# Retimed pipeline start-up and tail: in-place output slots, a third Q bank, and earlier PE and ACT warm-up

A Trainium2 kernel in raw Bass, reviewed for correctness before it was run.

## The reference

~~~python
import numpy as np
import jax
import jax.numpy as jnp
def _softmax(x, axis=-1):
    return jax.nn.softmax(x, axis=axis)
def _gelu(x):
    return jax.nn.gelu(x, approximate=True)
def _silu(x):
    return jax.nn.silu(x)
def _sigmoid(x):
    return jax.nn.sigmoid(x)
def _layernorm(x, axis=-1, eps=1e-05):
    m = jnp.mean(x, axis=axis, keepdims=True)
    v = jnp.var(x, axis=axis, keepdims=True)
    return (x - m) / jnp.sqrt(v + eps)
def _scatter_add(tgt, idx, src, axis=0):
    return tgt.at[idx].add(src)
def _segment_sum(src, seg, n):
    return jax.ops.segment_sum(src, seg, n)
kernel_name = 'mk_cond_resid_d2_seqx_r2_80887e'
def setup_inputs(seed: int=0):
    np.random.seed(seed)
    _w = jnp.asarray
    def _rec_inputs():
        import jax
        import jax.numpy as jnp
        _rk = jax.random.key(seed)
        x = 0.5 + 0.2887 * jax.random.normal(jax.random.fold_in(_rk, 1), (2, 2048, 512), jnp.float32)
        _lenS = 2048 - jax.random.randint(jax.random.fold_in(_rk, 7), (2,), 0, max(1, 2048 // 4) + 1, jnp.int32)
        _lenS2 = 2048 - jax.random.randint(jax.random.fold_in(_rk, 8), (2,), 0, max(1, 2048 // 4) + 1, jnp.int32)
        condB_zX = jax.random.uniform(jax.random.fold_in(_rk, 11), (2,), jnp.float32, 0.0, 0.983423)
        condB_zY = jax.random.uniform(jax.random.fold_in(_rk, 12), (2,), jnp.float32, 0.0, 0.979075)
        condB_zR = jax.random.uniform(jax.random.fold_in(_rk, 13), (2,), jnp.float32, 0.0, 0.9968)
        itok_B_0_2 = jax.random.randint(jax.random.fold_in(_rk, 14), (2,), 0, 3, jnp.int32)
        return (x, condB_zX, condB_zY, condB_zR, itok_B_0_2)
    x, condB_zX, condB_zY, condB_zR, itok_B_0_2 = _rec_inputs()
    def _L0_cond_setup():
        import jax, jax.numpy as jnp
        import numpy as np
        key = jax.random.key(seed)
        k1, k2, k3, k4 = jax.random.split(key, 4)
        B, H, W = (64, 512, 512)
        return {'y': jax.random.uniform(k1, (B, H, W), dtype=jnp.float32), 'zX': jax.random.uniform(k2, (B, 1), dtype=jnp.float32), 'zY': jax.random.uniform(k3, (B, 1), dtype=jnp.float32), 'zR': jax.random.uniform(k4, (B, 1), dtype=jnp.float32), 'dx': 1, 'dy': 1}
    _L0_cond_all = _L0_cond_setup()
    _L0_cond_in = {k: v for k, v in _L0_cond_all.items() if k in ()}
    del _L0_cond_all
    def _L1_cond_setup():
        import jax, jax.numpy as jnp
        import numpy as np
        NEG_INF = -1e+30
        key = jax.random.key(seed)
        k1, k2, k3, k4, k5 = jax.random.split(key, 5)
        B, S, D, A = (16, 512, 512, 128)
        hidden = jax.random.normal(k1, (B, S, D), dtype=jnp.float32)
        W1 = jax.random.normal(k2, (D, A), dtype=jnp.float32) / np.sqrt(D)
        b1 = jax.random.normal(k3, (A,), dtype=jnp.float32) * 0.01
        v = jax.random.normal(k4, (A,), dtype=jnp.float32) / np.sqrt(A)
        prompt_type_ids = jax.random.randint(k5, (B,), 0, 3, dtype=jnp.int32)
        return {'hidden': hidden, 'W1': W1, 'b1': b1, 'v': v, 'prompt_type_ids': prompt_type_ids}
    _L1_cond_all = _L1_cond_setup()
    _L1_cond_in = {k: v for k, v in _L1_cond_all.items() if k in ('W1', 'b1', 'v')}
    del _L1_cond_all
    return {'x': x, 'condB_zX': condB_zX, 'condB_zY': condB_zY, 'condB_zR': condB_zR, 'itok_B_0_2': itok_B_0_2, 'L1_cond_W1': _L1_cond_in['W1'], 'L1_cond_b1': _L1_cond_in['b1'], 'L1_cond_v': _L1_cond_in['v']}
def reference(x, condB_zX, condB_zY, condB_zR, itok_B_0_2, L1_cond_W1, L1_cond_b1, L1_cond_v):
    import jax
    import jax.numpy as jnp
    def _L0_cond_ref(y, zX, zY, zR, dx, dy):
        import jax, jax.numpy as jnp
        import numpy as np
        yp_x = jnp.pad(y, ((0, 0), (0, 0), (1, 1)), mode='reflect')
        lap_x = (yp_x[:, :, :-2] - 2.0 * y + yp_x[:, :, 2:]) / (dx * dx)
        yp_y = jnp.pad(y, ((0, 0), (1, 1), (0, 0)), mode='reflect')
        lap_y = (yp_y[:, :-2, :] - 2.0 * y + yp_y[:, 2:, :]) / (dy * dy)
        du_dt = zX[:, :, None] * lap_x + zY[:, :, None] * lap_y + zR[:, :, None] * y * (1.0 - y)
        return du_dt
    def _L1_cond_ref(hidden, W1, b1, v, prompt_type_ids):
        import jax, jax.numpy as jnp
        import numpy as np
        NEG_INF = -1e+30
        B, S, D = hidden.shape
        attn_in = jnp.tanh(jnp.einsum('bsd,da->bsa', hidden, W1) + b1)
        scores = jnp.einsum('bsa,a->bs', attn_in, v)
        idx = jnp.arange(S)
        j = idx[:, None]
        l = idx[None, :]
        prefix_m = l <= j
        postfix_m = l >= j
        cloze_m = l != j
        pt = prompt_type_ids[:, None, None]
        mask = jnp.where(pt == 0, prefix_m[None], jnp.where(pt == 1, postfix_m[None], cloze_m[None]))
        masked_scores = jnp.where(mask, scores[:, None, :], NEG_INF)
        p = jax.nn.softmax(masked_scores, axis=-1)
        cnt = jnp.sum(mask, axis=-1).astype(hidden.dtype)
        pooled = jnp.einsum('bjl,bld->bjd', p, hidden) / cnt[..., None]
        return pooled
    x = x + _L0_cond_ref(x, condB_zX[:, None], condB_zY[:, None], condB_zR[:, None], 1, 1)
    x = x + _L1_cond_ref(x, L1_cond_W1, L1_cond_b1, L1_cond_v, itok_B_0_2)
    return x
_drawn_inputs = setup_inputs
def setup_inputs(seed=0):
    import zlib
    import numpy as np
    out = dict(_drawn_inputs(seed))
    spreads = {}
    factors = {}
    for name, (base, spread) in spreads.items():
        noise = np.random.default_rng([zlib.crc32(name.encode()), seed]).standard_normal(out[name].shape)
        drawn = base * np.exp(spread * noise) if base else spread * noise
        out[name] = jnp.asarray(drawn.astype(out[name].dtype))
    for name, factor in factors.items():
        out[name] = (out[name] * factor).astype(out[name].dtype)
    return out
~~~

## The kernel before

This version passed the check below.

~~~python
from contextlib import ExitStack
import concourse.bass as bass
from concourse import mybir
NB = 2
S = 2048
D = 512
A = 128
P = 128
GB = 4
T = GB * P
NBLK = S // P
NG = S // T
TOT = NB * NBLK
GROUPS = NB * NG
DC = D // P
BIG = 1.0e30
V_MAX = 20.0
CLAMP = 80.0
XS = 4
LS = 4
XP = 2
OS = 4
RS = 5
TAIL = GB * (GROUPS - 3)
LAG = 4
def build(nc, x, zX, zY, zR, itok, W1, b1, v, out):
    f32, i32 = mybir.dt.float32, mybir.dt.int32
    ALU, ACT = mybir.AluOpType, mybir.ActivationFunctionType
    ctx = ExitStack()
    with ctx:
        def sb(name, shape, dt=f32):
            return ctx.enter_context(nc.sbuf_tensor(name, shape, dt))
        def pb(name):
            return ctx.enter_context(nc.psum_tensor(name, [P, 512], f32))
        def sem(name):
            return ctx.enter_context(nc.semaphore(name))
        xin = sb("xin", [P, XS, 2, D])
        xs = sb("xs", [P, 2, 2, D + 2])
        lr = sb("lr", [P, 2, 2, D])
        loc = sb("loc", [P, LS, 2, D])
        x1T = sb("x1T", [P, RS, DC, T])
        G = sb("G", [P, RS, DC, T])
        hT = sb("hT", [A, T])
        srow = sb("srow", [P, S])
        outs = sb("outs", [P, OS, D])
        ident = sb("ident", [P, P])
        tri = sb("tri", [P, NB, P])
        bT = sb("bT", [P, DC, 2 * TOT])
        W1s = sb("W1s", [P, DC, A])
        b1s = sb("b1s", [A, 1])
        vs = sb("vs", [A, 1])
        vrep = sb("vrep", [A, P])
        z = sb("z", [P, 3, NB])
        ti = sb("ti", [P, NB], i32)
        allow = sb("allow", [P, 3, NB])
        pen = sb("pen", [P, 3, NB])
        cslope = sb("cslope", [P, NB])
        cbase = sb("cbase", [P, NB])
        nzR = sb("nzR", [P, NB])
        cdia = sb("cdia", [P, NB])
        L_r = sb("L_r", [P, T + 1])
        ab = sb("ab", [P, 2, T])
        one = sb("one", [P, 1])
        cnt = sb("cnt", [P, NBLK])
        fac = sb("fac", [P, TOT])
        pooled = sb("pooled", [P, 2, D])
        vabs = sb("vabs", [A, 1])
        fast = sb("fast", [P, NB])
        fasti = sb("fasti", [P, NB], i32)
        mF = sb("mF", [P, S + 1])
        mB = sb("mB", [P, S + 1])
        LF = sb("LF", [P, S + 1])
        LB = sb("LB", [P, S + 1])
        w3 = sb("w3", [P, 3, T])
        rden = sb("rden", [P, T])
        tf = rden[:, 0:NB]
        t = rden[:, 8:8 + 3 * NB].rearrange("p (k n) -> p k n", k=3)
        cnti = rden[:, 32:32 + NBLK].bitcast(i32)
        dec = sb("dec", [P, T])
        brow = dec[0:2 * TOT, :]
        wgt = sb("wgt", [P, T])
        offd = wgt[:, 0:P]
        back = L_r
        carry = sb("carry", [P, DC])
        xps = [pb(f"xps{k}") for k in range(XP)]
        xbk = [pb(f"xbk{k}") for k in range(2)]
        qbk = [pb(f"qbk{k}") for k in range(2)]
        hps = pb("hps")
        def x1_bank(j):
            return (xbk + xps)[j % 4] if j >= TAIL else xbk[j % 2]
        lps = pb("lps")
        s_x = [sem(f"s_x_slot{k}") for k in range(XS)]
        s_v1 = sem("s_v1"); s_fast = sem("s_fast"); s_cnt = sem("s_cnt"); s_L = sem("s_L"); s_Lc = sem("s_Lc"); s_fac = sem("s_fac")
        s_bkQ = sem("s_bkQ"); s_pl = sem("s_pl")
        s_small = sem("s_small"); s_ti = sem("s_ti"); s_brow = sem("s_brow"); s_w = sem("s_w")
        s_pool = sem("s_pool")
        s_con = sem("s_con")
        s_tri = sem("s_tri"); s_bt = sem("s_bt"); s_vrep = sem("s_vrep"); s_bT = sem("s_bT")
        s_xs = sem("s_xs"); s_pad = sem("s_pad"); s_lr = [sem("s_lr_even"), sem("s_lr_odd")]; s_sq = sem("s_sq"); s_loc = sem("s_loc")
        s_A = sem("s_A"); s_xT = sem("s_xT"); s_fix = sem("s_fix")
        s_h = sem("s_h"); s_hT = sem("s_hT"); s_s = sem("s_s"); s_srow = sem("s_srow")
        s_G = sem("s_G"); s_bkx = sem("s_bkx"); s_o = sem("s_o")
        s_store = [sem(f"s_store{k}") for k in range(OS)]
        s_dve = sem("s_dve")
        s_dp = [sem(f"s_dp{n}") for n in range(NB)]
        s_dg = [sem(f"s_dg{n}") for n in range(NB)]
        s_arg = [sem(f"s_arg{n}") for n in range(NB)]
        s_exp = [sem(f"s_exp{n}") for n in range(NB)]
        s_garg = [sem(f"s_garg{n}") for n in range(NB)]
        s_gexp = [sem(f"s_gexp{n}") for n in range(NB)]
        block = ctx.enter_context(nc.Block())
        def small(eng, k, zz):
            eng.dma_start(z[:, k, :], zz.rearrange("(a n) -> a n", a=1).to_broadcast([P, NB])).then_inc(s_small, 16)
        @block.sync
        def _(sp):
            def load(p):
                if p >= XS:
                    sp.wait_ge(s_sq, p - XS + 1)
                    sp.wait_ge(s_xs, p - XS + 1)
                    sp.wait_ge(s_A, 2 * (p - XS + 1))
                n, h = divmod(p, NBLK // 2)
                src = x[n, h * 2 * P:(h + 1) * 2 * P, :].rearrange("(k p) d -> p k d", p=P)
                sp.dma_start(xin[:, p % XS, :, :], src).then_inc(s_x[p % XS], 16)
            def store(j):
                if j < 0:
                    return
                n, b = divmod(j, NBLK)
                sp.wait_ge(s_o, j + 1)
                sp.dma_start(out[n, b * P:(b + 1) * P, :], outs[:, j % OS, :]).then_inc(s_store[j % OS], 16)
            load(0)
            small(sp, 1, zY)
            for p in range(1, XS):
                load(p)
            sp.dma_start(W1s[:, :, :], W1.rearrange("(c p) a -> p c a", p=P)).then_inc(s_w, 16)
            sp.dma_start(b1s[:, :], b1.rearrange("(p a) -> p a", a=1)).then_inc(s_w, 16)
            sp.dma_start(vs[:, :], v.rearrange("(p a) -> p a", a=1)).then_inc(s_w, 16)
            sp.dma_start(ti[:, :], itok.rearrange("(a n) -> a n", a=1).to_broadcast([P, NB])).then_inc(s_ti, 16)
            rows = x.rearrange("n s d -> (n s) d")
            sp.dma_start(brow[1:TOT, :], rows[P - 1:NB * S - 1:P, :]).then_inc(s_brow, 16)
            sp.dma_start(brow[TOT:2 * TOT - 1, :], rows[P:NB * S:P, :]).then_inc(s_brow, 16)
            sp.wait_ge(s_brow, 32)
            for n in range(NB):
                above, below = n * NBLK, TOT + (n + 1) * NBLK - 1
                sp.dma_start(brow[above:above + 1, :], x[n, 1:2, :]).then_inc(s_brow, 16)
                sp.dma_start(brow[below:below + 1, :], x[n, S - 2:S - 1, :]).then_inc(s_brow, 16)
            for k in range(1, GROUPS - 1):
                j = GB * (k - 1 - LAG)
                load(2 * k + 2)
                store(j)
                store(j + 1)
                load(2 * k + 3)
                store(j + 2)
                store(j + 3)
            for j in range(GB * (GROUPS - 2 - LAG), TOT):
                store(j)
            for k in range(OS):
                sp.wait_ge(s_store[k], 16 * (TOT // OS))
        def x_there(eng, p):
            eng.wait_ge(s_x[p % XS], 16 * (p // XS + 1))
        def add_shifted(eng, p):
            w = xs[:, p % 2]
            eng.tensor_tensor(lr[:, p % 2, :, :], w[:, :, 0:D], w[:, :, 2:D + 2], ALU.add).then_inc(s_lr[p % 2], 1)
        @block.scalar
        def _(act):
            small(act, 0, zX)
            small(act, 2, zR)
            act.wait_ge(s_small, 48)
            def scale_square(p):
                src = xin[:, p % XS, :, :]
                x_there(act, p)
                if p >= 2:
                    act.wait_ge(s_lr[p % 2], p // 2)
                nc.scalar.activation(xs[:, p % 2, :, 1:D + 1], src, ACT.Copy, scale=z[:, 0, p // (NBLK // 2):p // (NBLK // 2) + 1]).then_inc(s_xs, 1)
                if p >= LS:
                    act.wait_ge(s_A, 2 * (p - LS + 1))
                nc.scalar.activation(loc[:, p % LS, :, :], src, ACT.Square).then_inc(s_sq, 1)
            def keep_x1T(i):
                k, b = divmod(i, GB)
                act.wait_ge(s_A, i + 1)
                if k >= RS:
                    act.wait_ge(s_bkx, GB * (k - RS + 1))
                nc.scalar.activation(x1T[:, k % RS, :, b * P:(b + 1) * P],
                                     xps[i % XP][:, :].rearrange("p (c t) -> p c t", c=DC), ACT.Copy).then_inc(s_xT, 1)
            def tanh(k):
                act.wait_ge(s_h, k + 1)
                if k >= 1:
                    act.wait_ge(s_s, k)
                if k == 0:
                    act.wait_ge(s_w, 48)
                nc.scalar.activation(hT[:, :], hps[:, :], ACT.Tanh, bias=b1s[:, 0:1]).then_inc(s_hT, 1)
            def keep_scores(k):
                act.wait_ge(s_s, k + 1)
                if k >= NG:
                    act.wait_ge(s_G, DC * (k - NG + 1))
                nc.scalar.activation(srow[:, (k % NG) * T:(k % NG + 1) * T], hps[:, :], ACT.Copy).then_inc(s_srow, 1)
            def exp_general(k):
                n, g = divmod(k, NG)
                if g < NG - 1:
                    return
                step = [0]
                def exp(tile):
                    step[0] += 1
                    act.wait_ge(s_garg[n], step[0])
                    nc.scalar.activation(tile, tile, ACT.Exp).then_inc(s_gexp[n], 1)
                with act.If(short[n] == 0):
                    for _ in range(NG):
                        exp(ab[:, :, :])
                    for _ in range(NG):
                        exp(ab[:, :, :])
                        exp(w3[:, :, :])
                with act.Else():
                    act.nop()
            def exp_prefix(k):
                n, g = divmod(k, NG)
                with act.If(short[n] != 0):
                    act.wait_ge(s_arg[n], g + 1)
                    nc.scalar.activation(ab[:, k % 2, :], ab[:, k % 2, :], ACT.Exp).then_inc(s_exp[n], 1)
                with act.Else():
                    act.nop()
            def scale_pooled(j):
                act.wait_ge(s_bkQ, j + 1)
                if j % GB == 0:
                    act.wait_ge(s_fac, j // GB + 1)
                if j >= 2:
                    act.wait_ge(s_o, j - 1)
                nc.scalar.activation(pooled[:, j % 2, :], qbk[j % 2][:, :], ACT.Copy, scale=fac[:, j:j + 1]).then_inc(s_pl, 1)
            scale_square(0)
            scale_square(1)
            for k in range(GROUPS + 1):
                j = GB * (k - LAG)
                more = k < GROUPS
                if more:
                    keep_x1T(GB * k)
                if k + 1 < GROUPS:
                    scale_square(2 * k + 2)
                if more:
                    keep_x1T(GB * k + 1)
                if k + 1 < GROUPS:
                    scale_square(2 * k + 3)
                if k >= 1:
                    tanh(k - 1)
                if more:
                    keep_x1T(GB * k + 2)
                if k == 1:
                    act.wait_ge(s_fast, 1)
                    short = [act.value_load(fasti[0:1, n:n + 1]) for n in range(NB)]
                if k >= 1:
                    keep_scores(k - 1)
                    exp_general(k - 1)
                early = k >= LAG and k % NG != 0
                if early:
                    scale_pooled(j)
                if more and k < LAG:
                    keep_x1T(GB * k + 3)
                if k >= 1:
                    exp_prefix(k - 1)
                if k >= LAG and not early:
                    scale_pooled(j)
                if k >= LAG:
                    scale_pooled(j + 1)
                if more and k >= LAG:
                    keep_x1T(GB * k + 3)
                if k >= LAG:
                    scale_pooled(j + 2)
                    scale_pooled(j + 3)
            for j in range(GB * (GROUPS + 1 - LAG), TOT):
                scale_pooled(j)
        @block.gpsimd
        def _(pool):
            seq = [0]
            def link(ins):
                seq[0] += 1
                ins.then_inc(s_pool, 1)
                pool.wait_ge(s_pool, seq[0])
            def reflect(p):
                pool.wait_ge(s_xs, p + 1)
                w = xs[:, p % 2]
                pool.tensor_copy(w[:, :, 0:1], w[:, :, 2:3]).then_inc(s_pad, 1)
                pool.tensor_copy(w[:, :, D + 1:D + 2], w[:, :, D - 1:D]).then_inc(s_pad, 1)
                if p % 2 == 1:
                    pool.wait_ge(s_pad, 2 * (p + 1))
                    if p >= 2:
                        pool.wait_ge(s_loc, p - 1)
                    add_shifted(pool, p)
            link(pool.memset(ident[:, :], 0.0))
            link(pool.affine_select(out=ident[:, :], in_=ident[:, :], compare_op=ALU.not_equal, fill=1.0, base=0,
                                    pattern=[[-1, P]], channel_multiplier=1))
            link(pool.memset(offd, 0.0))
            for side in (1, -1):
                link(pool.affine_select(out=offd, in_=offd, compare_op=ALU.not_equal, fill=1.0, base=side,
                                        pattern=[[-1, P]], channel_multiplier=1))
            pool.nop().then_inc(s_con, 1)
            reflect(0)
            pool.memset(one[:, :], 1.0).then_inc(s_cnt, 1)
            link(pool.iota(cnti[:, :], pattern=[[P, NBLK]], base=1, channel_multiplier=1))
            pool.tensor_copy(cnt[:, :], cnti[:, :]).then_inc(s_cnt, 1)
            for p in range(1, TOT // 2):
                reflect(p)
        @block.vector
        def _(dve):
            vec = nc.vector
            def chain(s):
                seq = [0]
                def link(ins):
                    seq[0] += 1
                    ins.then_inc(s, 1)
                    dve.wait_ge(s, seq[0])
                return link
            link = chain(s_dve)
            plink = [chain(s) for s in s_dp]
            glink = [chain(s) for s in s_dg]
            dve.wait_ge(s_small, 48)
            link(vec.tensor_tensor(cdia[:, :], z[:, 0, :], z[:, 1, :], ALU.add))
            link(vec.scalar_tensor_tensor(out=cdia[:, :], in0=cdia[:, :], scalar=-2.0, in1=z[:, 2, :], op0=ALU.mult, op1=ALU.add))
            link(vec.tensor_scalar(cdia[:, :], cdia[:, :], 1.0, None, ALU.add))
            link(vec.tensor_scalar(nzR[:, :], z[:, 2, :], -1.0, None, ALU.mult))
            dve.wait_ge(s_con, 1)
            for n in range(NB):
                link(vec.tensor_scalar(tri[:, n, :], ident[:, :], cdia[:, n:n + 1], None, ALU.mult))
                vec.scalar_tensor_tensor(out=tri[:, n, :], in0=offd, scalar=z[:, 1, n:n + 1], in1=tri[:, n, :],
                                         op0=ALU.mult, op1=ALU.add).then_inc(s_tri, 1)
            dve.wait_ge(s_tri, NB)
            def left_right(p):
                dve.wait_ge(s_pad, 2 * (p + 1))
                if p >= 2:
                    dve.wait_ge(s_loc, p - 1)
                add_shifted(vec, p)
            def local(p):
                n = p // (NBLK // 2)
                dve.wait_ge(s_lr[p % 2], p // 2 + 1)
                dve.wait_ge(s_sq, p + 1)
                to = loc[:, p % LS, :, :]
                vec.scalar_tensor_tensor(out=to, in0=to, scalar=nzR[:, n:n + 1], in1=lr[:, p % 2, :, :],
                                         op0=ALU.mult, op1=ALU.add).then_inc(s_loc, 1)
            def borders(k):
                n, g = divmod(k, NG)
                dve.wait_ge(s_xT, GB * (k + 1))
                if k == 0:
                    dve.wait_ge(s_bT, NB)
                w = x1T[:, k % RS, :, :].rearrange("p c (b t) -> p c b t", b=GB)
                for side, col in ((0, 0), (TOT, P - 1)):
                    at = side + GB * k
                    edge = w[:, :, :, col:col + 1].rearrange("p c b t -> p c (b t)")
                    vec.tensor_tensor(edge, edge, bT[:, :, at:at + GB], ALU.add).then_inc(s_fix, 1)
            def constants():
                dve.wait_ge(s_w, 48)
                vec.tensor_scalar(vrep[:, :], ident[:, :], 0.0, vs[:, 0:1], ALU.mult, ALU.add).then_inc(s_vrep, 1)
                vec.scalar_tensor_tensor(out=vabs[:, :], in0=vs[:, :], scalar=-1.0, in1=vs[:, :], op0=ALU.mult, op1=ALU.max).then_inc(s_vrep, 1)
                dve.wait_ge(s_bt, 1)
                border = lps[:, 0:DC * 2 * TOT].rearrange("p (c r) -> p c r", c=2 * DC)
                scaled = bT.rearrange("p c (s r) -> p (c s) r", s=2)
                for n in range(NB):
                    rows = slice(NBLK * n, NBLK * (n + 1))
                    vec.tensor_scalar(scaled[:, :, rows], border[:, :, rows], z[:, 1, n:n + 1], None, ALU.mult).then_inc(s_bT, 1)
            def flags():
                dve.wait_ge(s_ti, 16)
                dve.wait_ge(s_cnt, 2)
                link(vec.tensor_copy(tf[:, :], ti[:, :]))
                link(vec.tensor_scalar(t[:, 0, :], tf[:, :], 0.0, None, ALU.is_equal))
                link(vec.tensor_scalar(t[:, 1, :], tf[:, :], 1.0, None, ALU.is_equal))
                link(vec.tensor_tensor(t[:, 2, :], t[:, 0, :], t[:, 1, :], ALU.add))
                link(vec.tensor_scalar(t[:, 2, :], t[:, 2, :], -1.0, 1.0, ALU.mult, ALU.add))
                for k, flag in enumerate((1, 0, 2)):
                    link(vec.tensor_scalar(allow[:, k, :], t[:, flag, :], -1.0, 1.0, ALU.mult, ALU.add))
                link(vec.tensor_scalar(pen[:, :, :], allow[:, :, :], BIG, -BIG, ALU.mult, ALU.add))
                link(vec.tensor_tensor(cslope[:, :], t[:, 0, :], t[:, 1, :], ALU.subtract))
                link(vec.tensor_scalar(cbase[:, :], t[:, 1, :], float(S + 1), None, ALU.mult))
                link(vec.scalar_tensor_tensor(out=cbase[:, :], in0=t[:, 2, :], scalar=float(S - 1), in1=cbase[:, :],
                                              op0=ALU.mult, op1=ALU.add))
                dve.wait_ge(s_v1, 1)
                link(vec.tensor_scalar(fast[:, :], t[:, 0, :], 0.0, None, ALU.mult))
                link(vec.tensor_scalar(fast[:, :], fast[:, :], lps[:, 511:512], V_MAX, ALU.add, ALU.is_le))
                link(vec.tensor_tensor(fast[:, :], fast[:, :], t[:, 0, :], ALU.mult))
                vec.tensor_copy(fasti[:, :], fast[:, :]).then_inc(s_fast, 1)
                dve.wait_ge(s_fast, 1)
            def slot_free(k):
                if k >= RS:
                    dve.wait_ge(s_bkQ, GB * (k - RS + 1))
            def over_chunks(row):
                return row.rearrange("p (o t) -> p o t", o=1).to_broadcast([P, DC, T])
            def prefix_rho(k):
                n, g = divmod(k, NG)
                lk = plink[n]
                o = g * T
                dve.wait_ge(s_srow, k + 1)
                rho = ab[:, k % 2, :]
                if g == 0:
                    lk(vec.memset(rho[:, 0:1], 0.0))
                    vec.tensor_tensor(rho[:, 1:T], srow[:, 0:T - 1], srow[:, 1:T], ALU.subtract).then_inc(s_arg[n], 1)
                else:
                    vec.tensor_tensor(rho, srow[:, o - 1:o + T - 1], srow[:, o:o + T], ALU.subtract).then_inc(s_arg[n], 1)
            def prefix_L(k):
                n, g = divmod(k, NG)
                lk = plink[n]
                dve.wait_ge(s_exp[n], g + 1)
                if k >= 1:
                    dve.wait_ge(s_Lc, k)
                if g == 0:
                    dve.wait_ge(s_cnt, 2)
                    lk(vec.memset(L_r[:, 0:1], 0.0))
                else:
                    lk(vec.tensor_copy(L_r[:, 0:1], L_r[:, T:T + 1]))
                vec.tensor_tensor_scan(L_r[:, 1:T + 1], ab[:, k % 2, :], one[:, 0:1].to_broadcast([P, T]), L_r[:, 0:1],
                                       ALU.mult, ALU.add).then_inc(s_L, 1)
            def prefix_scan(k):
                n, g = divmod(k, NG)
                prefix_L(k)
                slot_free(k)
                dve.wait_ge(s_fix, 2 * (k + 1))
                for c in range(DC):
                    start = 0.0 if g == 0 else G[:, (k - 1) % RS, c, T - 1:T]
                    vec.tensor_tensor_scan(G[:, k % RS, c, :], ab[:, k % 2, :], x1T[:, k % RS, c, :], start,
                                           ALU.mult, ALU.add).then_inc(s_G, 1)
                dve.wait_ge(s_L, k + 1)
                dve.wait_ge(s_G, DC * (k + 1))
            def prefix_factor(k):
                n, g = divmod(k, NG)
                lk = plink[n]
                f = fac[:, GB * k:GB * (k + 1)]
                dve.wait_ge(s_Lc, k + 1)
                lk(vec.tensor_tensor(f, lps[:, 0:GB], cnt[:, GB * g:GB * (g + 1)], ALU.mult))
                vec.reciprocal(f, f).then_inc(s_fac, 1)
                dve.wait_ge(s_fac, k + 1)
            def general(k):
                n = k // NG
                lk = glink[n]
                step = [0]
                def exp(ins):
                    step[0] += 1
                    ins.then_inc(s_garg[n], 1)
                    dve.wait_ge(s_gexp[n], step[0])
                dve.wait_ge(s_srow, k + 1)
                dve.wait_ge(s_cnt, 2)
                dve.wait_ge(s_fix, 2 * (k + 1))
                dve.wait_ge(s_Lc, k)
                slot_free(k)
                for col, val in ((mF[:, 0:1], -BIG), (mB[:, S:S + 1], -BIG), (LF[:, 0:1], 0.0), (LB[:, S:S + 1], 0.0)):
                    lk(vec.memset(col, val))
                unit = one[:, 0:1].to_broadcast([P, T])
                lk(vec.tensor_tensor_scan(mF[:, 1:S + 1], srow[:, :], srow[:, :], mF[:, 0:1], ALU.max, ALU.max))
                lk(vec.tensor_tensor_scan(mB[:, 0:S][:, ::-1], srow[:, ::-1], srow[:, ::-1], mB[:, S:S + 1], ALU.max, ALU.max))
                for g in range(NG):
                    o, slot = g * T, (NG * n + g) % RS
                    lk(vec.tensor_tensor(ab[:, 0, :], mF[:, o:o + T], mF[:, o + 1:o + T + 1], ALU.subtract))
                    exp(vec.tensor_tensor(ab[:, 1, :], srow[:, o:o + T], mF[:, o + 1:o + T + 1], ALU.subtract))
                    lk(vec.tensor_tensor_scan(LF[:, o + 1:o + T + 1], ab[:, 0, :], ab[:, 1, :], LF[:, o:o + 1], ALU.mult, ALU.add))
                    lk(vec.tensor_tensor(G[:, slot, :, :], x1T[:, slot, :, :], over_chunks(ab[:, 1, :]), ALU.mult))
                    for c in range(DC):
                        row = G[:, slot, c, :]
                        start = 0.0 if g == 0 else G[:, (NG * n + g - 1) % RS, c, T - 1:T]
                        lk(vec.tensor_tensor_scan(row, ab[:, 0, :], row, start, ALU.mult, ALU.add))
                for g in reversed(range(NG)):
                    o, slot = g * T, (NG * n + g) % RS
                    lk(vec.tensor_tensor(ab[:, 0, :], mB[:, o + 1:o + T + 1], mB[:, o:o + T], ALU.subtract))
                    exp(vec.tensor_tensor(ab[:, 1, :], srow[:, o:o + T], mB[:, o:o + T], ALU.subtract))
                    lk(vec.tensor_tensor_scan(LB[:, o:o + T][:, ::-1], ab[:, 0, ::-1], ab[:, 1, ::-1], LB[:, o + T:o + T + 1],
                                              ALU.mult, ALU.add))
                    src = (mF[:, o:o + T], mB[:, o + 1:o + T + 1], srow[:, o:o + T])
                    lk(vec.tensor_scalar(rden[:, :], src[0], pen[:, 0, n:n + 1], None, ALU.add))
                    for q in (1, 2):
                        lk(vec.scalar_tensor_tensor(out=rden[:, :], in0=src[q], scalar=pen[:, q, n:n + 1], in1=rden[:, :],
                                                    op0=ALU.add, op1=ALU.max))
                    for q in range(3):
                        lk(vec.tensor_tensor(w3[:, q, :], src[q], rden[:, :], ALU.subtract))
                    exp(vec.tensor_scalar(w3[:, :, :], w3[:, :, :], CLAMP, None, ALU.min))
                    for q in range(3):
                        lk(vec.tensor_scalar(w3[:, q, :], w3[:, q, :], allow[:, q, n:n + 1], None, ALU.mult))
                    lk(vec.tensor_tensor(dec[:, :], w3[:, 0, :], LF[:, o:o + T], ALU.mult))
                    lk(vec.tensor_tensor(wgt[:, :], w3[:, 1, :], LB[:, o + 1:o + T + 1], ALU.mult))
                    lk(vec.tensor_tensor(dec[:, :], dec[:, :], wgt[:, :], ALU.add))
                    lk(vec.tensor_tensor(dec[:, :], dec[:, :], w3[:, 2, :], ALU.add))
                    lk(vec.tensor_tensor_scan(rden[:, :], unit, unit, float(o), ALU.mult, ALU.add))
                    lk(vec.tensor_scalar(wgt[:, :], rden[:, :], cslope[:, n:n + 1], cbase[:, n:n + 1], ALU.mult, ALU.add))
                    lk(vec.tensor_tensor(dec[:, :], dec[:, :], wgt[:, :], ALU.mult))
                    lk(vec.reciprocal(rden[:, :], dec[:, :]))
                    for q in range(3):
                        lk(vec.tensor_tensor(w3[:, q, :], w3[:, q, :], rden[:, :], ALU.mult))
                    for c in range(DC):
                        row, x1row = G[:, slot, c, :], x1T[:, slot, c, :]
                        if g == NG - 1:
                            lk(vec.memset(back[:, T:T + 1], 0.0))
                        else:
                            lk(vec.tensor_copy(back[:, T:T + 1], carry[:, c:c + 1]))
                        lk(vec.tensor_tensor(back[:, 0:T], x1row, ab[:, 1, :], ALU.mult))
                        lk(vec.tensor_tensor_scan(back[:, 0:T][:, ::-1], ab[:, 0, ::-1], back[:, 0:T][:, ::-1], back[:, T:T + 1],
                                                  ALU.mult, ALU.add))
                        lk(vec.tensor_copy(carry[:, c:c + 1], back[:, 0:1]))
                        lk(vec.tensor_tensor(wgt[:, 1:T], w3[:, 0, 1:T], row[:, 0:T - 1], ALU.mult))
                        if g == 0:
                            lk(vec.memset(wgt[:, 0:1], 0.0))
                        else:
                            before = G[:, (NG * n + g - 1) % RS, c, T - 1:T]
                            lk(vec.tensor_tensor(wgt[:, 0:1], w3[:, 0, 0:1], before, ALU.mult))
                        lk(vec.tensor_tensor(dec[:, :], w3[:, 1, :], back[:, 1:T + 1], ALU.mult))
                        lk(vec.tensor_tensor(row, w3[:, 2, :], x1row, ALU.mult))
                        lk(vec.tensor_tensor(row, row, wgt[:, :], ALU.add))
                        lk(vec.tensor_tensor(row, row, dec[:, :], ALU.add))
                vec.memset(carry[:, 0:1], 0.0).then_inc(s_G, NG * DC)
                dve.wait_ge(s_G, DC * (k + 1))
            def branch(*steps):
                n = steps[0][0] // NG
                same = [step for step in steps if step[0] // NG == n]
                with dve.If(short[n] != 0):
                    for k, short_path, _ in same:
                        short_path(k)
                with dve.Else():
                    for k, _, other in same:
                        other(k)
                if len(same) < len(steps):
                    branch(*steps[len(same):])
            def no_L(k):
                if k >= 1:
                    dve.wait_ge(s_Lc, k)
                vec.memset(L_r[0:1, :], 1.0).then_inc(s_L, 1)
                dve.wait_ge(s_L, k + 1)
            def scan_general(k):
                if k % NG == NG - 1:
                    general(k)
                else:
                    dve.nop()
            def one_factor(k):
                dve.wait_ge(s_Lc, k + 1)
                vec.memset(fac[:, GB * k:GB * (k + 1)], 1.0).then_inc(s_fac, 1)
            def output(j):
                dve.wait_ge(s_pl, j + 1)
                dve.wait_ge(s_bkx, j + 1)
                if j >= OS:
                    dve.wait_ge(s_store[j % OS], 16 * (j // OS))
                vec.tensor_tensor(outs[:, j % OS, :], pooled[:, j % 2, :], x1_bank(j)[:, :], ALU.add).then_inc(s_o, 1)
            left_right(0)
            local(0)
            local(1)
            constants()
            for k in range(GROUPS + 1):
                j = GB * (k - LAG)
                if k >= 1:
                    borders(k - 1)
                if k >= 2:
                    branch((k - 2, prefix_scan, no_L))
                if k + 1 < GROUPS:
                    left_right(2 * k + 2)
                    local(2 * k + 2)
                    if k == 0:
                        local(3)
                        flags()
                        short = [dve.value_load(fasti[0:1, n:n + 1]) for n in range(NB)]
                if k >= 2:
                    branch((k - 2, prefix_factor, one_factor), (k - 1, prefix_rho, scan_general))
                elif k == 1:
                    branch((0, prefix_rho, scan_general))
                if k >= LAG:
                    output(j)
                    output(j + 1)
                if 1 <= k < GROUPS - 1:
                    local(2 * k + 3)
                if k >= LAG:
                    output(j + 2)
                    output(j + 3)
            for j in range(GB * (GROUPS + 1 - LAG), TOT):
                if j == GB * (GROUPS + 1 - LAG) + 1:
                    branch((GROUPS - 1, prefix_scan, no_L))
                if j == TOT - GB:
                    branch((GROUPS - 1, prefix_factor, one_factor))
                output(j)
        @block.tensor
        def _(pe):
            mm = nc.tensor.matmul
            def stencil(i):
                n = i // NBLK
                p = i // 2
                ps = xps[i % XP]
                x_there(pe, p)
                pe.wait_ge(s_loc, p + 1)
                if i >= XP:
                    pe.wait_ge(s_xT, i - XP + 1)
                for c in range(DC):
                    to = ps[:, c * P:(c + 1) * P]
                    mm(to, xin[:, p % XS, i % 2, c * P:(c + 1) * P], tri[:, n, :], start=True, stop=False)
                    last = mm(to, loc[:, p % LS, i % 2, c * P:(c + 1) * P], ident[:, :], is_transpose=True, start=False, stop=True)
                last.then_inc(s_A, 1)
            def w1_product(k):
                pe.wait_ge(s_fix, 2 * (k + 1))
                if k >= 1:
                    pe.wait_ge(s_srow, k)
                else:
                    pe.wait_ge(s_w, 48)
                for c in range(DC):
                    last = mm(hps[:, :], W1s[:, c, :], x1T[:, k % RS, c, :], start=(c == 0), stop=(c == DC - 1))
                last.then_inc(s_h, 1)
            def scores(k):
                pe.wait_ge(s_hT, k + 1)
                mm(hps[:, :], vrep[:, :], hT[:, :], start=True, stop=True).then_inc(s_s, 1)
            def turn_L(k):
                pe.wait_ge(s_L, k + 1)
                if k >= 1:
                    pe.wait_ge(s_fac, k)
                else:
                    pe.wait_ge(s_fast, 1)
                for b in range(GB):
                    last = nc.tensor.transpose(lps[:, b:b + 1], L_r[0:1, 1 + b * P:1 + (b + 1) * P], ident[0:1, 0:1])
                last.then_inc(s_Lc, 1)
            def back_x1(j):
                k, b = divmod(j, GB)
                if TAIL <= j < TAIL + 4:
                    pe.wait_ge(s_xT, TOT)
                    pe.wait_ge(s_o, TAIL)
                elif j >= TAIL:
                    pe.wait_ge(s_o, j - 3)
                elif j >= 2:
                    pe.wait_ge(s_o, j - 1)
                for c in range(DC):
                    last = nc.tensor.transpose(x1_bank(j)[:, c * P:(c + 1) * P], x1T[:, k % RS, c, b * P:(b + 1) * P], ident[:, :])
                last.then_inc(s_bkx, 1)
            def back_Q(j):
                k, b = divmod(j, GB)
                pe.wait_ge(s_G, DC * (k + 1))
                if j >= 2:
                    pe.wait_ge(s_pl, j - 1)
                for c in range(DC):
                    last = nc.tensor.transpose(qbk[j % 2][:, c * P:(c + 1) * P], G[:, k % RS, c, b * P:(b + 1) * P], ident[:, :])
                last.then_inc(s_bkQ, 1)
            pe.wait_ge(s_con, 1)
            pe.wait_ge(s_tri, NB)
            for k in range(GROUPS + 1):
                j = GB * (k - LAG)
                more = k < GROUPS
                if more:
                    stencil(GB * k)
                    if k == 0:
                        pe.wait_ge(s_brow, 32 * (NB + 1))
                        for c in range(DC):
                            last = nc.tensor.transpose(lps[:, c * 2 * TOT:(c + 1) * 2 * TOT], brow[:, c * P:(c + 1) * P],
                                                       ident[0:2 * TOT, 0:2 * TOT])
                        last.then_inc(s_bt, 1)
                    stencil(GB * k + 1)
                if k >= LAG:
                    back_x1(j)
                if k >= 1:
                    w1_product(k - 1)
                if k >= LAG:
                    back_x1(j + 1)
                if k >= 2:
                    turn_L(k - 2)
                if more:
                    stencil(GB * k + 2)
                    if k == 0:
                        pe.wait_ge(s_vrep, 2)
                        pe.wait_ge(s_cnt, 2)
                        pe.wait_ge(s_bT, NB)
                        mm(lps[:, 511:512], one[:, 0:1].to_broadcast([A, P]), vabs[:, :], start=True, stop=True).then_inc(s_v1, 1)
                if k >= 1:
                    scores(k - 1)
                if k >= LAG:
                    back_Q(j)
                    back_Q(j + 1)
                if more:
                    stencil(GB * k + 3)
                if k >= LAG:
                    back_x1(j + 2)
                    back_Q(j + 2)
                    back_x1(j + 3)
                    back_Q(j + 3)
            for j in range(GB * (GROUPS + 1 - LAG), TOT):
                if j == TOT - GB:
                    turn_L(GROUPS - 1)
                back_Q(j)
                back_x1(j)
_INS = ["x", "condB_zX", "condB_zY", "condB_zR", "itok_B_0_2", "L1_cond_W1", "L1_cond_b1", "L1_cond_v"]
def kernel(**inputs):
    import numpy as np
    import concourse.bacc as bacc
    from concourse.bass_utils import run_bass_kernel_spmd
    nc = bacc.Bacc("TRN2", target_bir_lowering=False, num_devices=1)
    arrays, args = {}, []
    for name in _INS:
        a = np.ascontiguousarray(inputs[name])
        arrays[f"in_{name}"] = a
        args.append(nc.dram_tensor(f"in_{name}", a.shape, mybir.dt.from_np(a.dtype), kind="ExternalInput").ap())
    out = nc.dram_tensor("out", (NB, S, D), mybir.dt.float32, kind="ExternalOutput").ap()
    build(nc, *args, out)
    r = run_bass_kernel_spmd(nc, [arrays], core_ids=[0])
    return r.results[0]["out"]
~~~

## The change

The version shortens both ends of the pipeline. At the start it runs dummy matmuls to warm the tensor engine, loads the Exp table with a throw-away activation, scales a third tile early, and moves the flag computation into the second trip. `pooled` is dropped: ScalarE writes the scaled Q block straight into one of six `outs` slots and VectorE adds x1 in place. In the tail, output blocks from 16 on rotate over four x1 banks and three Q banks, with `hps` as the third Q bank once its last scores have been copied out.

~~~diff
--- before.py
+++ after.py
@@ -18,12 +18,13 @@
 CLAMP = 80.0
 XS = 4
 LS = 4
 XP = 2
-OS = 4
+OS = 6
 RS = 5
-TAIL = GB * (GROUPS - 3)
 LAG = 4
+WARM = 18
+TAIL = GB * (GROUPS - LAG)
 def build(nc, x, zX, zY, zR, itok, W1, b1, v, out):
     f32, i32 = mybir.dt.float32, mybir.dt.int32
     ALU, ACT = mybir.AluOpType, mybir.ActivationFunctionType
     ctx = ExitStack()
@@ -60,11 +61,11 @@
         cdia = sb("cdia", [P, NB])
         L_r = sb("L_r", [P, T + 1])
         ab = sb("ab", [P, 2, T])
         one = sb("one", [P, 1])
+        spare = sb("spare", [P, 1])
         cnt = sb("cnt", [P, NBLK])
         fac = sb("fac", [P, TOT])
-        pooled = sb("pooled", [P, 2, D])
         vabs = sb("vabs", [A, 1])
         fast = sb("fast", [P, NB])
         fasti = sb("fasti", [P, NB], i32)
         mF = sb("mF", [P, S + 1])
@@ -87,11 +88,13 @@
         qbk = [pb(f"qbk{k}") for k in range(2)]
         hps = pb("hps")
         def x1_bank(j):
             return (xbk + xps)[j % 4] if j >= TAIL else xbk[j % 2]
+        def q_bank(j):
+            return (qbk + [hps])[(j - TAIL) % 3] if j >= TAIL else qbk[j % 2]
         lps = pb("lps")
         s_x = [sem(f"s_x_slot{k}") for k in range(XS)]
-        s_v1 = sem("s_v1"); s_fast = sem("s_fast"); s_cnt = sem("s_cnt"); s_L = sem("s_L"); s_Lc = sem("s_Lc"); s_fac = sem("s_fac")
+        s_v1 = sem("s_v1"); s_fast = sem("s_fast"); s_one = sem("s_one"); s_cnt = sem("s_cnt"); s_L = sem("s_L"); s_Lc = sem("s_Lc"); s_fac = sem("s_fac")
         s_bkQ = sem("s_bkQ"); s_pl = sem("s_pl")
         s_small = sem("s_small"); s_ti = sem("s_ti"); s_brow = sem("s_brow"); s_w = sem("s_w")
         s_pool = sem("s_pool")
         s_con = sem("s_con")
@@ -153,9 +156,9 @@
                 store(j + 3)
             for j in range(GB * (GROUPS - 2 - LAG), TOT):
                 store(j)
             for k in range(OS):
-                sp.wait_ge(s_store[k], 16 * (TOT // OS))
+                sp.wait_ge(s_store[k], 16 * len(range(k, TOT, OS)))
         def x_there(eng, p):
             eng.wait_ge(s_x[p % XS], 16 * (p // XS + 1))
         def add_shifted(eng, p):
             w = xs[:, p % 2]
@@ -163,8 +166,10 @@
         @block.scalar
         def _(act):
             small(act, 0, zX)
             small(act, 2, zR)
+            act.wait_ge(s_one, 1)
+            nc.scalar.activation(spare[:, :], one[:, :], ACT.Exp)
             act.wait_ge(s_small, 48)
             def scale_square(p):
                 src = xin[:, p % XS, :, :]
                 x_there(act, p)
@@ -220,19 +225,20 @@
             def scale_pooled(j):
                 act.wait_ge(s_bkQ, j + 1)
                 if j % GB == 0:
                     act.wait_ge(s_fac, j // GB + 1)
-                if j >= 2:
-                    act.wait_ge(s_o, j - 1)
-                nc.scalar.activation(pooled[:, j % 2, :], qbk[j % 2][:, :], ACT.Copy, scale=fac[:, j:j + 1]).then_inc(s_pl, 1)
+                if j >= OS:
+                    act.wait_ge(s_store[j % OS], 16 * (j // OS))
+                nc.scalar.activation(outs[:, j % OS, :], q_bank(j)[:, :], ACT.Copy, scale=fac[:, j:j + 1]).then_inc(s_pl, 1)
             scale_square(0)
             scale_square(1)
+            scale_square(2)
             for k in range(GROUPS + 1):
                 j = GB * (k - LAG)
                 more = k < GROUPS
                 if more:
                     keep_x1T(GB * k)
-                if k + 1 < GROUPS:
+                if 1 <= k < GROUPS - 1:
                     scale_square(2 * k + 2)
                 if more:
                     keep_x1T(GB * k + 1)
                 if k + 1 < GROUPS:
@@ -240,23 +246,20 @@
                 if k >= 1:
                     tanh(k - 1)
                 if more:
                     keep_x1T(GB * k + 2)
-                if k == 1:
-                    act.wait_ge(s_fast, 1)
-                    short = [act.value_load(fasti[0:1, n:n + 1]) for n in range(NB)]
                 if k >= 1:
                     keep_scores(k - 1)
+                    if k == 1:
+                        act.wait_ge(s_fast, 1)
+                        short = [act.value_load(fasti[0:1, n:n + 1]) for n in range(NB)]
                     exp_general(k - 1)
-                early = k >= LAG and k % NG != 0
-                if early:
+                if k >= LAG:
                     scale_pooled(j)
                 if more and k < LAG:
                     keep_x1T(GB * k + 3)
                 if k >= 1:
                     exp_prefix(k - 1)
-                if k >= LAG and not early:
-                    scale_pooled(j)
                 if k >= LAG:
                     scale_pooled(j + 1)
                 if more and k >= LAG:
                     keep_x1T(GB * k + 3)
@@ -281,8 +284,9 @@
                     pool.wait_ge(s_pad, 2 * (p + 1))
                     if p >= 2:
                         pool.wait_ge(s_loc, p - 1)
                     add_shifted(pool, p)
+            pool.memset(one[:, :], 1.0).then_inc(s_one, 1)
             link(pool.memset(ident[:, :], 0.0))
             link(pool.affine_select(out=ident[:, :], in_=ident[:, :], compare_op=ALU.not_equal, fill=1.0, base=0,
                                     pattern=[[-1, P]], channel_multiplier=1))
             link(pool.memset(offd, 0.0))
@@ -290,9 +294,8 @@
                 link(pool.affine_select(out=offd, in_=offd, compare_op=ALU.not_equal, fill=1.0, base=side,
                                         pattern=[[-1, P]], channel_multiplier=1))
             pool.nop().then_inc(s_con, 1)
             reflect(0)
-            pool.memset(one[:, :], 1.0).then_inc(s_cnt, 1)
             link(pool.iota(cnti[:, :], pattern=[[P, NBLK]], base=1, channel_multiplier=1))
             pool.tensor_copy(cnt[:, :], cnti[:, :]).then_inc(s_cnt, 1)
             for p in range(1, TOT // 2):
                 reflect(p)
@@ -345,17 +348,18 @@
             def constants():
                 dve.wait_ge(s_w, 48)
                 vec.tensor_scalar(vrep[:, :], ident[:, :], 0.0, vs[:, 0:1], ALU.mult, ALU.add).then_inc(s_vrep, 1)
                 vec.scalar_tensor_tensor(out=vabs[:, :], in0=vs[:, :], scalar=-1.0, in1=vs[:, :], op0=ALU.mult, op1=ALU.max).then_inc(s_vrep, 1)
+            def turned_borders():
                 dve.wait_ge(s_bt, 1)
                 border = lps[:, 0:DC * 2 * TOT].rearrange("p (c r) -> p c r", c=2 * DC)
                 scaled = bT.rearrange("p c (s r) -> p (c s) r", s=2)
                 for n in range(NB):
                     rows = slice(NBLK * n, NBLK * (n + 1))
                     vec.tensor_scalar(scaled[:, :, rows], border[:, :, rows], z[:, 1, n:n + 1], None, ALU.mult).then_inc(s_bT, 1)
             def flags():
                 dve.wait_ge(s_ti, 16)
-                dve.wait_ge(s_cnt, 2)
+                dve.wait_ge(s_cnt, 1)
                 link(vec.tensor_copy(tf[:, :], ti[:, :]))
                 link(vec.tensor_scalar(t[:, 0, :], tf[:, :], 0.0, None, ALU.is_equal))
                 link(vec.tensor_scalar(t[:, 1, :], tf[:, :], 1.0, None, ALU.is_equal))
                 link(vec.tensor_tensor(t[:, 2, :], t[:, 0, :], t[:, 1, :], ALU.add))
@@ -395,9 +399,9 @@
                 dve.wait_ge(s_exp[n], g + 1)
                 if k >= 1:
                     dve.wait_ge(s_Lc, k)
                 if g == 0:
-                    dve.wait_ge(s_cnt, 2)
+                    dve.wait_ge(s_one, 1)
                     lk(vec.memset(L_r[:, 0:1], 0.0))
                 else:
                     lk(vec.tensor_copy(L_r[:, 0:1], L_r[:, T:T + 1]))
                 vec.tensor_tensor_scan(L_r[:, 1:T + 1], ab[:, k % 2, :], one[:, 0:1].to_broadcast([P, T]), L_r[:, 0:1],
@@ -429,9 +433,9 @@
                     step[0] += 1
                     ins.then_inc(s_garg[n], 1)
                     dve.wait_ge(s_gexp[n], step[0])
                 dve.wait_ge(s_srow, k + 1)
-                dve.wait_ge(s_cnt, 2)
+                dve.wait_ge(s_one, 1)
                 dve.wait_ge(s_fix, 2 * (k + 1))
                 dve.wait_ge(s_Lc, k)
                 slot_free(k)
                 for col, val in ((mF[:, 0:1], -BIG), (mB[:, S:S + 1], -BIG), (LF[:, 0:1], 0.0), (LB[:, S:S + 1], 0.0)):
@@ -523,11 +527,9 @@
                 vec.memset(fac[:, GB * k:GB * (k + 1)], 1.0).then_inc(s_fac, 1)
             def output(j):
                 dve.wait_ge(s_pl, j + 1)
                 dve.wait_ge(s_bkx, j + 1)
-                if j >= OS:
-                    dve.wait_ge(s_store[j % OS], 16 * (j // OS))
-                vec.tensor_tensor(outs[:, j % OS, :], pooled[:, j % 2, :], x1_bank(j)[:, :], ALU.add).then_inc(s_o, 1)
+                vec.tensor_tensor(outs[:, j % OS, :], outs[:, j % OS, :], x1_bank(j)[:, :], ALU.add).then_inc(s_o, 1)
             left_right(0)
             local(0)
             local(1)
             constants()
@@ -541,8 +543,10 @@
                     left_right(2 * k + 2)
                     local(2 * k + 2)
                     if k == 0:
                         local(3)
+                        turned_borders()
+                    if k == 1:
                         flags()
                         short = [dve.value_load(fasti[0:1, n:n + 1]) for n in range(NB)]
                 if k >= 2:
                     branch((k - 2, prefix_factor, one_factor), (k - 1, prefix_rho, scan_general))
@@ -600,68 +604,78 @@
                     last = nc.tensor.transpose(lps[:, b:b + 1], L_r[0:1, 1 + b * P:1 + (b + 1) * P], ident[0:1, 0:1])
                 last.then_inc(s_Lc, 1)
             def back_x1(j):
                 k, b = divmod(j, GB)
-                if TAIL <= j < TAIL + 4:
+                if j >= TAIL + 4:
+                    pe.wait_ge(s_o, j - 3)
+                elif j >= TAIL + 2:
                     pe.wait_ge(s_xT, TOT)
-                    pe.wait_ge(s_o, TAIL)
-                elif j >= TAIL:
-                    pe.wait_ge(s_o, j - 3)
                 elif j >= 2:
                     pe.wait_ge(s_o, j - 1)
                 for c in range(DC):
                     last = nc.tensor.transpose(x1_bank(j)[:, c * P:(c + 1) * P], x1T[:, k % RS, c, b * P:(b + 1) * P], ident[:, :])
                 last.then_inc(s_bkx, 1)
             def back_Q(j):
                 k, b = divmod(j, GB)
                 pe.wait_ge(s_G, DC * (k + 1))
-                if j >= 2:
+                if j >= TAIL + 3:
+                    pe.wait_ge(s_pl, j - 2)
+                elif j == TAIL + 2:
+                    pe.wait_ge(s_srow, GROUPS)
+                elif j >= 2:
                     pe.wait_ge(s_pl, j - 1)
                 for c in range(DC):
-                    last = nc.tensor.transpose(qbk[j % 2][:, c * P:(c + 1) * P], G[:, k % RS, c, b * P:(b + 1) * P], ident[:, :])
+                    last = nc.tensor.transpose(q_bank(j)[:, c * P:(c + 1) * P], G[:, k % RS, c, b * P:(b + 1) * P], ident[:, :])
                 last.then_inc(s_bkQ, 1)
             pe.wait_ge(s_con, 1)
+            for _ in range(WARM):
+                mm(hps[:, 0:P], ident[:, :], ident[:, :], start=True, stop=True)
             pe.wait_ge(s_tri, NB)
-            for k in range(GROUPS + 1):
+            for k in range(GROUPS):
                 j = GB * (k - LAG)
-                more = k < GROUPS
-                if more:
-                    stencil(GB * k)
-                    if k == 0:
-                        pe.wait_ge(s_brow, 32 * (NB + 1))
-                        for c in range(DC):
-                            last = nc.tensor.transpose(lps[:, c * 2 * TOT:(c + 1) * 2 * TOT], brow[:, c * P:(c + 1) * P],
-                                                       ident[0:2 * TOT, 0:2 * TOT])
-                        last.then_inc(s_bt, 1)
-                    stencil(GB * k + 1)
+                stencil(GB * k)
+                if k == 1:
+                    pe.wait_ge(s_vrep, 2)
+                    pe.wait_ge(s_one, 1)
+                    pe.wait_ge(s_bT, NB)
+                    mm(lps[:, 511:512], one[:, 0:1].to_broadcast([A, P]), vabs[:, :], start=True, stop=True).then_inc(s_v1, 1)
+                stencil(GB * k + 1)
                 if k >= LAG:
                     back_x1(j)
                 if k >= 1:
                     w1_product(k - 1)
                 if k >= LAG:
                     back_x1(j + 1)
                 if k >= 2:
                     turn_L(k - 2)
-                if more:
-                    stencil(GB * k + 2)
-                    if k == 0:
-                        pe.wait_ge(s_vrep, 2)
-                        pe.wait_ge(s_cnt, 2)
-                        pe.wait_ge(s_bT, NB)
-                        mm(lps[:, 511:512], one[:, 0:1].to_broadcast([A, P]), vabs[:, :], start=True, stop=True).then_inc(s_v1, 1)
+                stencil(GB * k + 2)
                 if k >= 1:
                     scores(k - 1)
                 if k >= LAG:
                     back_Q(j)
                     back_Q(j + 1)
-                if more:
-                    stencil(GB * k + 3)
+                if k == 0:
+                    pe.wait_ge(s_brow, 32 * (NB + 1))
+                    for c in range(DC):
+                        last = nc.tensor.transpose(lps[:, c * 2 * TOT:(c + 1) * 2 * TOT], brow[:, c * P:(c + 1) * P],
+                                                   ident[0:2 * TOT, 0:2 * TOT])
+                    last.then_inc(s_bt, 1)
+                stencil(GB * k + 3)
                 if k >= LAG:
                     back_x1(j + 2)
                     back_Q(j + 2)
                     back_x1(j + 3)
                     back_Q(j + 3)
-            for j in range(GB * (GROUPS + 1 - LAG), TOT):
+            back_x1(TAIL)
+            back_x1(TAIL + 1)
+            w1_product(GROUPS - 1)
+            turn_L(GROUPS - 2)
+            back_x1(TAIL + 2)
+            scores(GROUPS - 1)
+            back_Q(TAIL)
+            back_Q(TAIL + 1)
+            back_Q(TAIL + 2)
+            for j in range(TAIL + 3, TOT):
                 if j == TOT - GB:
                     turn_L(GROUPS - 1)
                 back_Q(j)
                 back_x1(j)
~~~

## The check

The check is the build for the chip, then a run in the instruction-level simulator with its race detector on. The run must end, and the outputs must be finite and agree with the reference within bounds. The ways it can end:

A. it passes
B. a data race: two accesses to the same memory (SBUF, PSUM or DRAM) that nothing orders, a PSUM bank conflict among them
C. a semaphore race: a wait that different increments can meet, or an increment or clear that is not ordered with a wait and can change what the wait sees
D. deadlock or hang: instructions wait on each other for ever, whether the build finds the cycle, the simulator stops, or the run times out
E. NaN or inf turns up in an output or on the way
F. wrong values: finite, but they differ from the reference by more than the check allows
G. a read of memory that was never written or still holds another tile's data, or an access out of bounds
H. the build refuses the kernel: no space, an operand or instruction that the hardware rules do not allow, or a check of the builder such as low-precision accumulation
I. the chip stops the program with an error

## The review, before the run

Constants: GROUPS=8, TOT=32, TAIL=16, OS=6, RS=5.

**`hps` as a Q bank (highest risk).** `q_bank` gives `hps` to j=18, 21, 24, 27, 30.
- Its earlier users are the warm matmuls, `w1_product`, `scores`, `tanh` and `keep_scores`.
- PE issues `scores(GROUPS - 1)` before `back_Q(TAIL + 2)`, which waits `s_srow >= 8`. That is the last ACT read of scores.
- From j=19 on, `s_pl >= j - 2` means `scale_pooled(j-3)` is done, which is the previous user of the same bank in a rotation of three.
- For j=16 and 17 the wait is `s_pl >= j - 1`, covering blocks 14 and 15 in `qbk[0]` and `qbk[1]`. Correct.

**x1 banks.**
- Blocks 16 and 17 reuse `xbk` after 14 and 15 (`s_o >= 15`, `16`).
- Blocks 18 and 19 take `xps` after `s_xT >= 32`, so all `keep_x1T` reads are finished.
- From 20 on, `s_o >= j - 3` covers block j-4. Correct.

**`outs`.**
- `scale_pooled(j)` waits `s_store[j % OS] >= 16 * (j // OS)`. The stores to that slot before j number exactly j//6.
- `output(j)` waits `s_pl >= j + 1` before its in-place add, and `store(j)` waits `s_o >= j + 1`.
- Store j cannot be issued before that ACT wait is met, so each slot semaphore has one DMA in flight.
- The final waits are six stores for slots 0 and 1 and five for the others, which totals 32.

**Deadlock through stores.** ACT now blocks on stores, and SP mixes stores with loads.
- `scale_pooled(6)` (ACT trip 5) needs store 0, behind `load(12)`. That needs `s_sq >= 9` and `s_A >= 18`, met in trip 4.
- `scale_pooled(10)` needs store 4, behind `load(14)`, which needs `s_A >= 22` from trip 5.
- `scale_pooled(12)` needs store 6, behind `load(15)`, which needs `s_A >= 24`. No cycle.

**`scale_pooled(j)` before `exp_prefix` at k=4 and 8.**
- At k=8 `back_Q(16)` needs `s_G >= 20`. On the short path scan 4 ran in DVE trip 6. On the general path `exp_general(7)` comes earlier on ACT.
- PE reaches it through `w1_product(7)` (`borders(7)`), `turn_L(6)` and `scores(7)`. None needs `exp_prefix(7)`.
- At k=4 `back_Q(0)` depends on scan 0 or `general(3)`, again independent of `exp_prefix(3)`.

**Last groups.** DVE runs scan 7 before `output(21)`, needing from the other engines only `s_bkQ >= 12`, `s_Lc >= 7` and the exponentials. `turn_L(7)` precedes `back_Q(28)`, and factor 7 precedes `output(28)`. PE gets there with `s_o >= 24`.

**Start-up.**
- `scale_square(2)` waits `s_lr[0] >= 1`, from `left_right(0)`, which needs nothing later from ACT. Loop trips then issue 3, 4, 5 … 15 once each.
- `lps`: border transposes signal `s_bt`, `turned_borders` signals `s_bT`, and the v1 matmul waits for it. `flags` reads column 511 after `s_v1`, and `turn_L(0)` waits `s_fast`.
- PE issues v1 after `stencil(4)`, which needs `local(2)` from DVE trip 0. So `flags` in trip 1 can finish.
- ACT waits for `s_fast` after `keep_scores(0)`, and `short` exists before its first use on both engines.
- `one` has a single increment. PE, ACT, both DVE paths and the Exp preload wait on `s_one`. `flags` waits on the single remaining `s_cnt` increment.
- `scores(0)` still follows the `s_vrep` wait.

**Warm matmuls.** `ident` is ready at `s_con`. The Trainium skill's PSUM page says matmuls complete in program order, and `w1_product(0)` starts with `start=(c == 0)`, so no warm data survives.

**Space.** Two more output slots replace `pooled` exactly, so SBUF grows only by the small `spare` column. My estimate is about 210,300 bytes per partition, under the roughly 208 KiB the Trainium skill's SBUF page gives. PSUM stays at eight banks.

**Numerics.** Same product and sum in fp32. `spare` holds exp(1) and is never read.

Least trust: the hand-over of `hps` and the rearranged tail order on PE.

Chances: A 90%, B 3%, C 1%, D 3%, E 0.5%, F 1%, G 0.5%, H 0.7%, I 0.3%.
Forecast: A.

## The result

The version passed the check.

## Which parts matter

Each of these was run through the same check:

- the change without its part at lines 617 to 663 (from `if j >= 2:`) of the kernel before: deadlocked ("DeadlockException: Deadlock detected! / simulate(): machine quiescent with 11 timeline(s) still parked — deadlock: /   core 0 I-214: parked on SemWait { wait: SyncWait { sync_type: semaphore, id: 129, ant_name: Some("s_A"), wait_mode: sem_ge_imm, wait_value: Some(4), wait_reg: None }, receive_overhead_ns: 8 }")

## Why

**What the run with a part left out shows.** Without the change to the tensor-engine lines from `if j >= 2:` in `back_Q` to the head of the tail loop, the kernel deadlocks. The message names one of 11 parked timelines, on `s_A` at value 4. It does not name the holder; the code gives it.

- GpSimd signals the `one` memset with `.then_inc(s_one, 1)`. The single increment left on `s_cnt` comes from `pool.tensor_copy(cnt[:, :], cnti[:, :])`.
- The old PE loop, in its first trip, runs `stencil(0)`, the border transposes, `stencil(1)`, `stencil(2)`, then `pe.wait_ge(s_cnt, 2)`, and only later `stencil(3)`.
- `s_cnt` stops at 1, so PE parks there with `s_A` at 3.
- `keep_x1T(3)` on ScalarE and `load(5)` on SP both wait for 4. Either fits the message.

In the full change every engine that reads `one` first waits for `s_one`, and `flags` waits with `dve.wait_ge(s_cnt, 1)`. `cnt` is still safe in `prefix_factor`, since VectorE passed that wait in `flags` earlier.

**Start-up order.** PE issues the v1 product after `stencil(4)`, which needs the third increment of `s_loc`. VectorE gives that with `local(2)` in trip 0, before `flags` in trip 1. The product also waits `pe.wait_ge(s_bT, NB)`, so `turned_borders` has read `lps` first. `turn_L(0)` waits for `s_fast`, so column 511 has been read before `lps` is written again.

**`hps` as third Q bank.** On PE, `scores(GROUPS - 1)` stands before `back_Q(TAIL)`. If the second batch item takes the general path, `back_Q(16)` needs the increments of `general(7)`, which waits for `s_srow` 8, hence for those scores. With `back_Q(TAIL)` placed first, that path would hang (not run). `back_Q(18)` overwrites `hps` only after `pe.wait_ge(s_srow, GROUPS)`. From block 19 on, `s_pl >= j - 2` says that block j-3, the bank's previous user, has been read. The old wait on `j - 1` would be stricter and lose overlap, while `j - 3` would let a bank be overwritten under ScalarE (not run).

**x1 banks.** Blocks 16 and 17 follow 14 and 15 through `s_o >= j - 1`. Blocks 18 and 19 enter `xps` after `s_xT` reaches `TOT`. Later blocks wait `s_o >= j - 3`, a rotation of four.

**`outs` in place.** ScalarE writes a slot after `act.wait_ge(s_store[j % OS], 16 * (j // OS))`, VectorE adds after `s_pl`, and SP stores after `s_o`. Six does not divide 32, so the last wait had to become `16 * len(range(k, TOT, OS))`. The old `TOT // OS` would ask for five stores in slots 0 and 1, which make six (not run).

**Not settled.** The one reduced run stops in the first trip, so it says nothing of the tail, of `hps` or of `outs`. Those rest on the pass and on the counts. The prompt types drawn are not shown, so neither is which of the two paths each batch item took.

## On a chip

The warm matmuls and the early Exp are there for speed. The Trainium skill's page on TensorE says the clock gate follows a free-running activity window, so how much `WARM = 18` gains has to be timed on a chip; no timing is shown. The PSUM and slot hand-overs rest on semaphores in the code, and no chip run is shown.

## The review in hindsight

The forecast was right. The start-up step that the reduced run later bore out was "`one` has a single increment. PE, ACT, both DVE paths and the Exp preload wait on `s_one`", together with "`flags` waits on the single remaining `s_cnt` increment". The old PE loop still asked for two, and with it the kernel hung.

For the tail, the deciding steps were the order of `scores(GROUPS - 1)` before `back_Q(TAIL + 2)` and the counts for three Q banks and four x1 banks. The trace of stores behind loads on SP closed the new way in which ScalarE could block. These agree with the pass, but no run isolates them.

One gap: the review notes that the general path has `exp_general(7)` earlier on ACT, yet does not spell out that PE must issue `scores(GROUPS - 1)` before `back_Q(TAIL)` for that path to move at all. It named `hps` and the tail as least trusted; the only failure shown came from the start-up.

## What to carry to other kernels

When one semaphore is split into two, list every wait on the old one on every engine and check which of the two each now needs, or both, and at what count. Here a single leftover `pe.wait_ge(s_cnt, 2)` accounts for a hang reported on `s_A`, a different semaphore. In a deadlock report, the named wait may be a symptom: find the wait at which the engine that should signal it stands, and repeat until a wait whose semaphore can never reach its value, or a cycle, turns up.
